# A change to a kernel

A Trainium2 kernel in raw Bass. Each change is traced through the code before it is run; then its result is given, and at the end why.

## The inputs

From the reference program:

~~~python
kernel_name = 'mk_decoder_preln_d2_seqx_r8_51af06'
~~~

The reference program's inputs, by name, type and shape:

~~~text
x: float32 [32, 128, 128]
ctx_1024: float32 [32, 128, 128]
itok_S_0_31: int32 [128]
L0_attn_W_DQ: float32 [64, 8]
L0_attn_W_UQ: float32 [8, 64]
L0_attn_W_DKV: float32 [128, 8]
L0_attn_W_UKV: float32 [16, 128]
L0_attn_W_QR: float32 [64, 8]
L0_attn_W_KR: float32 [64, 8]
L0_attn_W_O: float32 [8, 8]
L0_attn_q_norm_w: float32 [8]
L0_attn_k_norm_w: float32 [8]
L0_xattn_Wq: float32 [128, 128]
L0_xattn_Wkv: float32 [128, 16]
L0_xattn_Wc: float32 [128, 128]
L0_ffn_wf: float32 [128, 128]
L0_ffn_uf: float32 [128, 128]
L0_ffn_bf: float32 [128]
L0_ffn_wi: float32 [128, 128]
L0_ffn_ui: float32 [128, 128]
L0_ffn_bi: float32 [128]
L0_ffn_wc: float32 [128, 128]
L0_ffn_uc: float32 [128, 128]
L0_ffn_bc: float32 [128]
L0_ffn_wo: float32 [128, 128]
L0_ffn_uo: float32 [128, 128]
L0_ffn_bo: float32 [128]
L0_ffn_in_c: float32 [128]
L1_attn_Wq: float32 [128, 128]
L1_attn_bq: float32 [128]
L1_attn_Wk: float32 [128, 128]
L1_attn_bk: float32 [128]
L1_attn_Wv: float32 [128, 128]
L1_attn_bv: float32 [128]
L1_attn_Wp: float32 [128, 128]
L1_attn_bp: float32 [128]
L1_attn_Wo: float32 [128, 128]
L1_attn_bo: float32 [128]
L1_attn_u: float32 [1, 16, 1, 8]
L1_attn_v: float32 [1, 16, 1, 8]
L1_ffn_w_gate: float32 [16, 128]
L1_ffn_w1_e: float32 [16, 64, 128]
L1_ffn_w3_e: float32 [16, 64, 128]
L1_ffn_w2_e: float32 [16, 128, 64]
L1_ffn_w1_s: float32 [128, 128]
L1_ffn_w3_s: float32 [128, 128]
L1_ffn_w2_s: float32 [128, 128]
~~~

## The kernel

This version passes the check below. Parts that the changes do not touch are left out, as marked.

~~~python
from contextlib import ExitStack
import concourse.bass as bass
from concourse import mybir
F32 = mybir.dt.float32
BF16 = mybir.dt.bfloat16
I32 = mybir.dt.int32
ALU = mybir.AluOpType
ACT = mybir.ActivationFunctionType
AX = mybir.AxisListType
NB, S, D = 32, 128, 128
H, HD = 16, 8
R, PT = 4, 4
GW = 32
LN_EPS = 1e-5
# ... lines 15 to 17 left out
STACK, USED = 64, 48
# ... lines 19 to 23 left out
C_ID, C_CAUSAL, C_HEAD, C_REP, C_SIN = 0, 128, 256, 272, 400
C_TIE_G, C_TIE_E, C_PARTS = 528, 544, 800
C_END = 802
EX, FW = 16, 64
# ... lines 28 to 30 left out
def wait(eng, sem, count):
    if isinstance(count, int) and count <= 0:
        return
    eng.wait_ge(sem, count)
# ... lines 35 to 37 left out
def body_pairs(eng, body, tail=1):
# ... lines 39 to 46 left out
def body_quads(eng, body, tail=1):
# ... lines 48 to 64 left out
def decoder(nc, t, out):
    with ExitStack() as ctx:
        def sb(name, shape, dt=F32):
            return ctx.enter_context(nc.sbuf_tensor(name, shape, dt))
        def sems(prefix, names):
            return [ctx.enter_context(nc.semaphore(f"{prefix}_{n}")) for n in names.split()]
        X = sb("X", [S, NB, D])
        consts = sb("consts", [128, C_END])
        ident = consts[:, C_ID:C_ID + 128]
        identb = sb("identb", [128, 128], BF16)
        causal4 = sb("causal4", [128, PT, 128], BF16)
# ... lines 76 to 78 left out
        stats = sb("stats", [S, 6])
        meanvar = sb("meanvar", [S, 2])
        carrier = sb("carrier", [1, 1])
        vareps = sb("vareps", [S, 1])
        rstd = sb("rstd", [S, 1])
        minus_half = sb("minus_half", [S, 32])
        xn = sb("xn", [S, 1, D])
        xnT = sb("xnT", [D, S])
        squares = sb("squares", [S, 2 * H, HD])
# ... lines 88 to 92 left out
        kn2 = sb("kn2", [S, H, HD])
        qT = sb("qT", [128, 2, H // 2, S], BF16)
        kT = sb("kT", [128, 2, H // 2, S], BF16)
# ... lines 96 to 98 left out
        probs = sb("probs", [S, 2, PT, S])
        probsT = sb("probsT", [S, 2, PT, S])
# ... lines 101 to 117 left out
        stacks = sb("stacks", [S, 3, H, STACK], BF16)
        staged = sb("staged", [S, 3, H, HD])
        rest = sb("rest", [S, H, HD])
        KEYS = 192
        ctxT = sb("ctxT", [D, NB, S])
        w_qx = sb("w_qx", [D, D])
        w_kv = sb("w_kv", [D, 2 * HD])
        w_kvx = sb("w_kvx", [D, 2, STACK // HD, HD])
        w_cx = sb("w_cx", [D, D])
# ... lines 127 to 130 left out
        key_rest = sb("key_rest", [128, KEYS])
        kstack = sb("kstack", [128, 4, KEYS], BF16)
        v8 = sb("v8", [S, 4, 3, GW])
        wx = sb("wx", [D, 4, D])
        uc = sb("uc", [D, 4, D])
# ... lines 136 to 138 left out
        bias3_top = sb("bias3_top", [3, 3, D], BF16)
        bias3_rest = sb("bias3_rest", [3, 3, D])
        bias3_parts = sb("bias3_parts", [128, 3, D], BF16)
        part_marks = sb("part_marks", [3, 2])
# ... lines 143 to 150 stand in the diff
        wqkv = sb("wqkv", [D, 3, D])
        w_p = sb("w_p", [D, D])
        w_o1 = sb("w_o1", [D, D])
        bias_rows = sb("bias_rows", [S, 7, D])
# ... lines 155 to 158 left out
        pos_rows = sb("pos_rows", [S, 2, H, S + 1])
        pos_score = sb("pos_score", [S, 2, H, S])
        summed = sb("summed", [S, 2, PT, S])
        topmost = sb("topmost", [S, 2, PT])
# ... lines 163 to 175 stand in the diff
        shiftedT = seqT[:, 16:24, :].rearrange("k a s -> k (a s)").bitcast(BF16).rearrange("k (a t s) -> k a t s", a=2, t=H // 2)
        w_gate = sb("w_gate", [D, EX])
# ... lines 178 to 184 stand in the diff
        top = sb("top", [S, 4, 4, 2, 2])
        pair_hi, pair_lo = top[:, :, :, 0, :], top[:, :, :, 1, :]
        best = sb("best", [S, 2, 4, 4])
        group_score = sb("group_score", [S, 4, 4])
# ... lines 189 to 192 left out
        scores_space = pos_score[:, :, :, :].rearrange("s a h k -> s (a h k)")
        expert_gt = scores_space[:, 0:1024].rearrange("s (k e f) -> s k e f", k=4, e=EX)
        expert_eq = scores_space[:, 1024:2048].rearrange("s (k e f) -> s k e f", k=4, e=EX)
        expert_rank = sb("expert_rank", [S, 4, EX])
        chosen = sb("chosen", [S, 4, EX])
        total = sb("total", [S, 4])
        combine = sb("combine", [S, 4, EX])
# ... lines 200 to 205 left out
        ld = Phase()
        [ld.x, ld.w, ld.c, ld.b, ld.g, ld.d, ld.e, ld.f] = sems("ld", "x w c b g d e f")
        k0 = Phase()
        [k0.zero, k0.ones, k0.half, k0.kvzero, k0.wqx, k0.cast, k0.qnws, k0.qkw, k0.fold, k0.carry, k0.mask] = sems(
            "k0", "zero ones half kvzero wqx cast qnws qkw fold carry mask")
        A = Phase()
        [A.proj, A.sq, A.ms, A.mse, A.rr, A.qn, A.qtop, A.kn1, A.kn2, A.kn, A.ktop, A.split, A.hs, A.v,
         A.qT_ps, A.qT, A.kT_ps, A.kT, A.s, A.mx, A.nm, A.again_ps, A.again, A.s2, A.p, A.o, A.on,
         A.x] = sems(
            "a", "proj sq ms mse rr qn qtop kn1 kn2 kn ktop split hs v qT_ps qT kT_ps kT s mx nm again_ps again s2 p o "
            "on x")
        norm = sems("norm", "stats aggr var rstd xn xnT_ps xnT")
        def share_norm(q, base):
# ... lines 219 to 221 left out
        way_back = sems("back", "oT oT_ps rec")
# ... lines 223 to 232 left out
        [B.proj, B.q, B.kv, B.split, B.ks, B.vT_ps, B.v, B.qT_ps, B.qT, B.s, B.mx, B.nm, B.again_ps, B.again,
         B.s2, B.s2b, B.p, B.pb, B.o, B.on, B.aT_ps, B.aT, B.y, B.x] = sems(
            "b", "proj q kv split ks vT_ps v qT_ps qT s mx nm again_ps again s2 s2b p pb o on aT_ps aT y "
# ... lines 236 to 243 left out
        probs_sum = probs
        C = Phase()
        [C.g, C.g2, C.f, C.c, C.keep, C.fresh, C.cell, C.zero_cell, C.scaled, C.padded, C.z, C.h, C.hT_ps, C.x] = sems(
            "c", "g g2 f c keep fresh cell zero_cell scaled padded z h hT_ps x")
# ... lines 248 to 252 left out
        P = Phase()
        [P.proj, P.q, P.split, P.v, P.bias, P.qT_ps, P.qT, P.kT_ps, P.kT,
         P.e, P.es, P.s, P.add, P.less, P.p, P.pT_ps, P.o, P.on, P.aT_ps, P.aT,
         P.y, P.x, P.bqs, P.zeroed, P.pos, P.shift, P.padded, P.parts] = sems(
            "d", "proj q split v bias qT_ps qT kT_ps kT e es s add less p pT_ps o "
            "on aT_ps aT y x bqs zeroed pos shift padded parts")
        P.skewed, P.placed = sems("d_skewed", "0 1 2 3"), sems("d_placed", "0 1 2 3")
# ... lines 260 to 265 left out
        P.weights, P.out_free, P.attn_free = P.p, P.on, P.aT_ps
        P.score_bank = quads[0:2]
        P.prob_bank, P.out_bank, P.ln_bank, P.pos_bank, P.head_bank = bank[2:4], bank[4], bank[5], bank[6], bank[7]
# ... lines 269 to 275 stand in the diff
        ORDER = [0, 1, 2, 3, 4, 5, 6, 7]
        BACK = [(4, 5), (5, 6), (6, 8), (0, 4)]
# ... lines 278 to 284 stand in the diff
            wait(dve, q.aggr, prev)
            for k in range(4):
                last = dve.bn_stats(stats4[:, k, :], X[:, at(4 * g + k), :])
            last.then_inc(q.stats, 1)
        def ln_group_second(dve, q, g, par):
            prev = g + q.base
            wait(dve, q.stats, prev + 1)
            wait(dve, q.xn, prev - 1)
            wait(dve, q.var, prev)
            dve.memset(carrier[0:1, :], 0.0)
            for k in range(4):
                last = dve.bn_aggr(meanvar4[:, par, k, :], stats4[:, k, :])
            last.then_inc(q.aggr, 1)
            wait(dve, q.aggr, prev + 1)
            wait(dve, q.rstd, prev - 1)
            dve.tensor_scalar(vareps4[:, at(4 * g, 4)].unsqueeze(2), meanvar4[:, par, :, 1:2], LN_EPS, None, ALU.add).then_inc(q.var, 1)
        def ln_group_stats(dve, q, g, par):
            ln_group_first(dve, q, g)
            ln_group_second(dve, q, g, par)
        def ln_group_rstd(pool, q, g):
            wait(pool, q.var, q.base + g + 1)
            wait(pool, q.xn, q.base + g - 1)
            pool.tensor_tensor(out=rstd4[:, at(4 * g, 4)], in0=vareps4[:, at(4 * g, 4)], in1=minus_half[:, 0:4], op=ALU.pow).then_inc(q.rstd, 1)
        def ln_group_apply(dve, q, g, par):
            wait(dve, q.rstd, q.base + g + 1)
            wait(dve, q.xnT_ps, q.base + g)
            for k in range(4):
                last = dve.tensor_scalar(xn4[:, k:k + 1, :], X[:, at(4 * g + k), :], meanvar4[:, par, k, 0:1], rstd4[:, at(4 * g + k)],
                                         ALU.subtract, ALU.mult)
# ... lines 314 to 355 stand in the diff
            wait(act, E.xnT_ps, E.base + g + 1)
            if g >= NB // 8:
                wait(act, P.s, (NB - 3 + g - NB // 8) * R)
            act.activation(seqT[:, 4 * slot:4 * slot + 4, :], E.ln_banks[g % 2].rearrange("d (b s) -> d b s", b=4), ACT.Copy).then_inc(E.xnT, 1)
        def turn_group(pe, q, n):
            wait(pe, q.xn, q.base + n + 1)
            wait(pe, q.xnT, q.base + n)
            for k in range(4):
                last = pe.transpose(q.ln_bank[:, k * S:(k + 1) * S], xn4[:, k, :], ident)
            last.then_inc(q.xnT_ps, 1)
        F = Phase()
        [F.cast, F.gate, F.scores, F.route, F.ties, F.split, F.cT_ps, F.cT, F.h1, F.h3, F.silu, F.gated, F.a,
         F.y, F.x, F.spread, F.zeroed] = sems(
            "f", "cast gate scores route ties split cT_ps cT h1 h3 silu gated a y x spread zeroed")
        share_norm(F, 3 * NB + NB // 2)
        F.h1_bank, F.h3_bank = bank[0:2], bank[2:4]
        F.combine_bank, F.y_bank, F.ln_bank, F.gate_bank = bank[4], bank[5], bank[6], bank[7]
# ... lines 373 to 377 left out
        [done.out] = sems("done", "out")
        block = ctx.enter_context(nc.Block())
        def ln_stats(dve, q, b, prev):
            prev = prev + q.base
            wait(dve, q.aggr, prev)
            dve.bn_stats(stats[:, :], X[:, at(b), :]).then_inc(q.stats, 1)
            wait(dve, q.stats, prev + 1)
            wait(dve, q.xn, prev)
            wait(dve, q.var, prev)
            dve.memset(carrier[0:1, :], 0.0)
            dve.bn_aggr(meanvar[:, :], stats[:, :]).then_inc(q.aggr, 1)
            wait(dve, q.aggr, prev + 1)
            wait(dve, q.rstd, prev)
            dve.tensor_scalar(vareps[:, :], meanvar[:, 1:2], LN_EPS, None, ALU.add).then_inc(q.var, 1)
        def turn_xn(pe, q, n, free, free_count):
            wait(pe, q.xn, q.base + n + 1)
            wait(pe, free, free_count)
            pe.transpose(q.ln_bank[:, 0:S], xn[:, 0, :], ident).then_inc(q.xnT_ps, 1)
        def save_xnT(act, q, n, dst, free, free_count):
            wait(act, q.xnT_ps, q.base + n + 1)
            wait(act, free, free_count)
            act.activation(dst, q.ln_bank[:, 0:S], ACT.Copy).then_inc(q.xnT, 1)
        def split_heads(pool, which, slots, sem, count, begin):
            src, stack = staged[:, which, :, :], stacks[:, which, :, :].rearrange("s h (t d) -> s h t d", d=HD)
            def part(i):
                first, n, step = slots[i]
# ... lines 404 to 416 left out
        def part_slots(which, slots, i):
            first, n, step = slots[i]
            return stacks[:, which, :, :].rearrange("s h (t d) -> s h t d", d=HD)[:, :, first:first + (n - 1) * step + 1:step, :]
        def first_part(act, which, slots, src, sem):
            n = slots[0][1]
            act.activation(part_slots(which, slots, 0), src.unsqueeze(2).broadcast_to([S, H, n, HD]), ACT.Copy).then_inc(sem, 1)
        def other_parts(dve, which, slots, sem, count):
# ... lines 424 to 427 left out
            dve.tensor_copy(part_slots(which, slots, 1), rest[:, :, :].unsqueeze(2).broadcast_to([S, H, n, HD])).then_inc(sem, 1)
# ... lines 429 to 431 left out
        def turn_stack(pe, q, which, sem, to=None):
# ... lines 433 to 446 left out
        def turn_attn(pe, q, n):
            wait(pe, q.on, n + 1)
            wait(pe, q.aT, n)
            pe.transpose(q.attn_space, attn[:, 0, :, :].rearrange("s h d -> s (h d)"), ident).then_inc(q.aT_ps, 1)
# ... lines 451 to 462 left out
        def ln_rstd(pool, q, n):
            wait(pool, q.var, q.base + n + 1)
            wait(pool, q.xn, q.base + n)
            pool.tensor_tensor(out=rstd[:, :], in0=vareps[:, :], in1=minus_half[:, 0:1], op=ALU.pow).then_inc(q.rstd, 1)
        def ln_apply(dve, q, b, n):
            wait(dve, q.rstd, q.base + n + 1)
            wait(dve, q.xnT_ps, q.base + n)
            dve.tensor_scalar(xn[:, :, :], X[:, at(b), :], meanvar[:, 0:1], rstd[:, 0:1],
                              ALU.subtract, ALU.mult).then_inc(q.xn, 1)
        def row_max(dve, q, n, r):
            wait(dve, q.summed, n * R + r + 1)
# ... lines 474 to 479 left out
            dve.tensor_reduce(out, scores, AX.X, ALU.max, negate=True).then_inc(q.mx, 1)
# ... lines 481 to 493 left out
        def save_probsT(dve, q, n, r):
            wait(dve, q.pT_ps, n * R + r + 1)
            wait(dve, q.o, n * R + r - 1)
            dve.tensor_copy(probsT[:, r % 2, :, :].rearrange("s p k -> s (p k)"), q.prob_bank[r % 2]).then_inc(q.pT, 1)
# ... lines 498 to 507 left out
        def save_outT(act, q, n):
            wait(act, q.o, (n + 1) * R)
            wait(act, q.oT_ps, q.first + n)
            act.activation(outT[:, :, :].rearrange("k r s -> k (r s)"), q.out_bank, ACT.Copy).then_inc(q.oT, 1)
        def turn_out(pe, q, n):
            wait(pe, q.oT, q.first + n + 1)
# ... lines 514 to 516 left out
        def normalise(dve, q, n, denominators=None):
            turned = q.out_bank.rearrange("s (h k) -> s h k", h=H)
            wait(dve, q.oT_ps, q.first + n + 1)
# ... lines 520 to 522 left out
            wait(dve, q.rec, q.first + n + 1)
# ... lines 524 to 539 left out
        LOADS_F = 9 * 16
        @block.sync
        def _(sp):
            sp.dma_start(consts[:, :], t["consts"]).then_inc(ld.c, 16)
            for dst, src in [(w_dq, t["L0_attn_W_DQ"]), (w_uqT, t["L0_attn_W_UQ"]),
# ... lines 545 to 549 left out
                sp.dma_start(dst[:, :], src).then_inc(ld.w, 16)
            for dst, src in [(w_qx[:, :], t["L0_xattn_Wq"]), (w_cx[:, :], t["L0_xattn_Wc"])]:
                sp.dma_start(dst, src).then_inc(ld.b, 16)
            sp.dma_start(w_kv[:, :], t["L0_xattn_Wkv"]).then_inc(ld.b, 16)
            sp.dma_start(ctxT[:, :, :], t["ctx_1024"]).then_inc(ld.b, 16)
            for i, name in enumerate(["wf", "wi", "wc", "wo"]):
                sp.dma_start(wx[:, i, :], t["L0_ffn_" + name]).then_inc(ld.g, 16)
            for i, name in enumerate(["uf", "ui", "uc", "uo"]):
                sp.dma_start(uc[:, i, :], t["L0_ffn_" + name]).then_inc(ld.g, 16)
            for i, name in enumerate(["bf", "bi", "bc", "bo"]):
                sp.dma_start(gate_bias[:, i:i + 1], t["L0_ffn_" + name].rearrange("(m a) -> m a", a=1)).then_inc(ld.g, 16)
            for i, name in enumerate(["bf", "bi", "bc"]):
                sp.dma_start(bias3[:, i, :], t["L0_ffn_" + name].partition_broadcast(3)).then_inc(ld.g, 16)
            sp.dma_start(cell0[:, :], t["L0_ffn_in_c"].rearrange("(m a) -> m a", a=1)).then_inc(ld.g, 16)
            for i, name in enumerate(["Wq", "Wk", "Wv"]):
                sp.dma_start(wqkv[:, i, :], t["L1_attn_" + name]).then_inc(ld.d, 16)
            sp.dma_start(w_p[:, :], t["L1_attn_Wp"]).then_inc(ld.d, 16)
            sp.dma_start(w_o1[:, :], t["L1_attn_Wo"]).then_inc(ld.d, 16)
            for i, name in enumerate(["bq", "u", "v", "bk", "bv", "bp", "bo"]):
# ... lines 569 to 571 left out
                sp.dma_start(bias_rows[:, i, :], row.partition_broadcast(S)).then_inc(ld.d, 16)
            sp.dma_start(itok[0:1, :], t["itok_S_0_31"].rearrange("(a s) -> a s", a=1)).then_inc(ld.e, 16)
            sp.dma_start(w_gate[:, :], t["L1_ffn_w_gate"]).then_inc(ld.f, 16)
            for dst, name in [(w_up1, "w1"), (w_up3, "w3")]:
                sp.dma_start(dst[:, 0:TILES - 1, :].rearrange("h t m -> h (t m)"),
                             t[f"L1_ffn_{name}_e"].rearrange("h e f -> h (e f)")).then_inc(ld.f, 16)
                sp.dma_start(dst[:, TILES - 1, :], t[f"L1_ffn_{name}_s"]).then_inc(ld.f, 16)
            pairs = t["L1_ffn_w2_e"].rearrange("f (t p) h -> p f t h", p=2)
            for p in range(2):
                sp.dma_start(w_down[p * FW:(p + 1) * FW, 0:TILES - 1, :], pairs[p]).then_inc(ld.f, 16)
            sp.dma_start(w_down[:, TILES - 1, :], t["L1_ffn_w2_s"]).then_inc(ld.f, 16)
            sp.wait_ge(ld.e, 16)
            sp.wait_ge(A.x, NB)
            for chunk in (2, 3):
# ... lines 586 to 595 stand in the diff
                sp.sem_inc(k0.carry, 1)
                wait(sp, P.placed[r], 16 * (n - 1))
                sp.sem_inc(k0.carry, 1)
                sp.dma_start(skew[par][heads].rearrange("h (i c) -> i h c", i=S), pos_rows[:, par, heads, :]).then_inc(P.skewed[r], 16)
            def read_shifted(n, par, r):
# ... lines 601 to 607 left out
                sp.dma_start(pos_score[:, par, heads, :], skew[par][heads, S:S * (S + 1)].rearrange("h (i j) -> i h j", i=S))\
# ... lines 609 to 618 left out
                write_rows(n, par, 2)
                read_shifted(n, par, 0)
                write_rows(n, par, 3)
                read_shifted(n, par, 1)
# ... lines 623 to 634 stand in the diff
                             y_chunk[i % 4]).then_inc(E.written[i % 4], 16)
            for written in E.written:
                sp.wait_ge(written, 16 * (NB + CHUNKS // 4))
            for i in range(4):
                first, last = BACK[i]
                sp.dma_start(yT[:, 4 * first:4 * last, :], y_rows[:, 4 * first:4 * last, :]).then_inc(E.back[i], 16)
            for g in range(NG):
                sp.wait_ge(F.x, g + 1)
                sp.dma_start(out[4 * g:4 * g + 4].rearrange("b s d -> s b d"), X[:, 4 * g:4 * g + 4, :]).then_inc(done.out, 16)
            sp.wait_ge(done.out, 16 * NG)
        @block.gpsimd
        def _(pool):
            pool.dma_start(X[:, :, :], t["x"].rearrange("b s d -> s b d")).then_inc(ld.x, 16)
            pool.memset(stacks[:, :, :, :], 0.0).then_inc(k0.zero, 1)
            pool.wait_ge(k0.zero, 1)
            pool.memset(stacks[:, KEY, :, MAX_SLOT:MAX_SLOT + 2], 1.0).then_inc(k0.zero, 1)
# ... lines 651 to 653 left out
            pool.memset(minus_half[:, :], -0.5).then_inc(k0.half, 1)
            pool.memset(w_kvx[:, :, :, :], 0.0).then_inc(k0.kvzero, 1)
# ... lines 656 to 662 left out
            pool.memset(pos_rows[:, :, :, 0:1], 0.0).then_inc(P.zeroed, 1)
            pool.wait_ge(k0.half, 1)
            def rms_rsqrt(n, par, i):
                wait(pool, A.mse, n + 1)
                wait(pool, A.qn if i == 0 else A.kn1, n - 1)
                pool.tensor_tensor(out=rr[:, par, i * H:(i + 1) * H], in0=ms_eps[:, i * H:(i + 1) * H],
                                   in1=minus_half[:, 0:H], op=ALU.pow).then_inc(A.rr, 1)
# ... lines 670 to 707 left out
            def cross_attention():
# ... lines 709 to 713 left out
                def key_top_2(n):
                    wait(pool, B.ks, 4 * n + 2)
                    pool.sem_inc(k0.carry, 1)
                    pool.tensor_copy(key_top[:, :], key_rest[:, :]).then_inc(B.ks, 1)
# ... lines 718 to 748 left out
                pool.memset(spreadb[:, :, :], 0.0).then_inc(F.zeroed, 1)
                pool.memset(parts3[:, :, :], 0.0).then_inc(F.zeroed, 1)
                body_quads(pool, body)
            cross_attention()
            def recurrence():
                pool.wait_ge(B.x, NB)
                ln_group_rstd(pool, C, 0)
                with pool.Fori(1, STEP_GROUPS) as g:
                    ln_group_rstd(pool, C, g)
            recurrence()
            def relative_attention():
                def output_bias(n):
                    wait(pool, P.xn, P.base + n + 1)
                    pool.tensor_tensor(out=X[:, at(n), :], in0=X[:, at(n), :], in1=bias_rows[:, 6:7, :], op=ALU.add)\
# ... lines 763 to 778 left out
                pool.wait_ge(ld.d, LOADS_D)
                pool.wait_ge(P.zeroed, 1)
# ... lines 781 to 787 left out
                ln_rstd(pool, P, 3)
                output_bias(3)
                body_pairs(pool, body, tail=2)
# ... lines 791 to 797 stand in the diff
            def experts():
                by_expert = [S, 4, EX, EX]
                lower_e = consts[:, C_TIE_E:C_TIE_E + EX * EX].rearrange("s (a e f) -> s a e f", a=1, e=EX)\
# ... lines 801 to 810 left out
                ln_group_rstd(pool, F, 0)
                ln_group_rstd(pool, F, 1)
                with pool.Fori(1, NG - 1) as g:
                    ln_group_rstd(pool, F, g + 1)
# ... lines 815 to 818 left out
        def _(dve):
            dve.wait_ge(ld.c, 16)
            dve.wait_ge(ld.w, LOADS)
            dve.tensor_copy(identb[:, :], ident).then_inc(k0.cast, 1)
            dve.tensor_copy(causal4[:, :, :], consts[:, C_CAUSAL:C_CAUSAL + S].unsqueeze(1).broadcast_to([S, PT, S])).then_inc(k0.cast, 1)
            dve.wait_ge(k0.mask, 1)
            dve.tensor_copy(causalT4[:, :, :], A.key_bank.bitcast(BF16)[:, 0:S].unsqueeze(1).broadcast_to([S, PT, S])).then_inc(k0.mask, 1)
# ... lines 826 to 840 left out
            def rms_sum(n):
                wait(dve, A.sq, n + 1)
                wait(dve, A.mse, n)
                dve.tensor_reduce(ms[:, :], squares[:, :, :], AX.X, ALU.add).then_inc(A.ms, 1)
# ... lines 845 to 847 left out
            def query(n, par, four):
# ... lines 849 to 851 left out
                dve.tensor_tensor(staged[:, par, :, :], projected[:, four, 0, :, :],
                                  rr[:, par, 0:H].unsqueeze(2).broadcast_to([S, H, HD]), ALU.mult).then_inc(A.qn, 1)
# ... lines 854 to 859 left out
            def key_1(n, par, four):
                wait(dve, A.rr, 2 * n + 2)
                wait(dve, A.kn2, n)
                dve.tensor_tensor(kn1[:, :, :], projected[:, four, 1, :, :],
                                  rr[:, par, H:2 * H].unsqueeze(2).broadcast_to([S, H, HD]), ALU.mult).then_inc(A.kn1, 1)
            def key_2(n):
                wait(dve, A.kn1, n + 1)
                wait(dve, A.kn, n)
                dve.tensor_tensor(kn2[:, :, :], kn1[:, :, :], qkw[:, :, :].broadcast_to([S, H, HD]), ALU.mult).then_inc(A.kn2, 1)
            def key_3(n, four):
                wait(dve, A.kn2, n + 1)
                wait(dve, A.ktop, n)
                dve.tensor_tensor(staged[:, KEY, :, :], kn2[:, :, :], projected[:, four, 2, :, :], ALU.add).then_inc(A.kn, 1)
            def largest(n, par, r):
# ... lines 874 to 876 left out
                first = head(r, 0)
                dve.tensor_reduce(rowmax[:, par, first:first + 2 * PT - 1:2], A.max_bank[r % 2].rearrange("s (p k) -> s p k", p=PT),
                                  AX.X, ALU.max, negate=True).then_inc(A.mx, 1)
            def place_max(n, par):
# ... lines 881 to 883 left out
                dve.tensor_copy(top, rowmax[:, par, :].unsqueeze(2)).then_inc(A.nm, 1)
                wait(dve, A.nm, 2 * n + 1)
                dve.tensor_tensor(low, rowmax[:, par, :].unsqueeze(2), top, ALU.subtract).then_inc(A.nm, 1)
# ... lines 887 to 912 left out
            dve.wait_ge(ld.x, 16)
# ... lines 914 to 1020 left out
            def recurrence():
                def cell(s):
                    wait(dve, C.f, s + 1)
                    dve.scalar_tensor_tensor(out=keep[:, :], in0=gates[:, 0, :], scalar=1.0, in1=cell2[:, :],
                                             op0=ALU.add, op1=ALU.mult).then_inc(C.keep, 1)
# ... lines 1026 to 1031 left out
                dve.wait_ge(ld.g, LOADS_C)
                dve.tensor_scalar(uc[:, 0:2, :], uc[:, 0:2, :], 0.25, None, ALU.mult).then_inc(C.scaled, 1)
                dve.tensor_scalar(uc[:, 2:4, :], uc[:, 2:4, :], 0.5, None, ALU.mult).then_inc(C.scaled, 1)
                dve.tensor_scalar(wx[:, 0:2, :], wx[:, 0:2, :], 0.5, None, ALU.mult).then_inc(C.scaled, 1)
                dve.memset(ones3[:, :], 1.0).then_inc(C.scaled, 1)
                dve.tensor_tensor(part_marks[:, 0:1], ident[0:3, 1:2], ident[0:3, 2:3], ALU.add).then_inc(C.scaled, 1)
                dve.tensor_scalar(bias3[:, 0:2, :], bias3[:, 0:2, :], 0.5, None, ALU.mult).then_inc(C.scaled, 1)
                dve.wait_ge(C.scaled, 6)
                dve.tensor_scalar(part_marks[:, 1:2], ident[0:3, 2:3], -1.0, None, ALU.mult).then_inc(C.scaled, 1)
# ... lines 1041 to 1077 left out
                dve.wait_ge(ld.d, LOADS_D)
# ... lines 1079 to 1090 left out
                dve.memset(stacks[:, Q, :, USED:USED + 3], 1.0).then_inc(P.bqs, 1)
# ... lines 1092 to 1097 left out
                dve.tensor_reduce(ms[:, 0:H], kn1[:, :, :], AX.X, ALU.add).then_inc(P.shift, 1)
# ... lines 1099 to 1106 left out
                for i in range(3):
                    dve.wait_ge(P.shift, 2 * (i + 1))
                    dve.tensor_copy(stacks[:, K, :, USED + i:USED + i + 1], ms[:, 0:H].unsqueeze(2)).then_inc(P.shift, 1)
                    if i < 2:
                        dve.wait_ge(P.shift, 2 * i + 3)
                        dve.tensor_tensor(ms[:, 0:H].unsqueeze(2), ms[:, 0:H].unsqueeze(2),
                                          stacks[:, K, :, USED + i:USED + i + 1], ALU.subtract).then_inc(P.shift, 1)
# ... lines 1114 to 1124 left out
                def residual_h(g, par):
                    wait(dve, C.hT_ps, g + 1)
                    dve.tensor_tensor(X[:, at(4 * g, 4), :], X[:, at(4 * g, 4), :],
# ... lines 1128 to 1130 left out
            def relative_attention():
# ... lines 1132 to 1138 left out
                def add_max(n, par, r):
# ... lines 1140 to 1144 left out
                    for p in range(PT):
                        last = dve.tensor_tensor_reduce(summed[:, r % 2, p, :], P.score_bank[r % 2][:, p, :], pos_score[:, par, r * PT + p, :],
                                                        1.0, -3.0e38, ALU.add, ALU.max, topmost[:, r % 2, p:p + 1])
                    last.then_inc(P.add, 1)
                def take_max(n, r):
                    wait(dve, P.add, n * R + r + 1)
                    dve.tensor_tensor(summed[:, r % 2, :, :], summed[:, r % 2, :, :],
                                      topmost[:, r % 2, :].unsqueeze(2).broadcast_to([S, PT, S]), ALU.subtract).then_inc(P.less, 1)
                def body(b, par, left):
                    later = not isinstance(b, int) or b > 0
                    take_max(b, 1)
                    if left >= 4:
# ... lines 1157 to 1168 stand in the diff
                    take_max(b, 2)
                    add_max(b, par, 3)
                    take_max(b, 3)
                    if left >= 1:
                        add_max(b + 1, 1 - par, 0)
# ... lines 1174 to 1187 stand in the diff
                norm(0)
                residual_h(2, 0)
                residual_h(3, 1)
                norm(1)
# ... lines 1192 to 1200 left out
                take_max(0, 0)
                add_max(0, 0, 1)
                body_pairs(dve, body, tail=2)
                normalise(dve, P, NB - 1)
# ... lines 1205 to 1214 stand in the diff
                    slot = in_group_slots(g)
                    dve.wait_ge(E.back[[0, 1, 2, 2, 3, 3, 3, 3][g]], 16 * (NB + 1))
                    dve.tensor_tensor(X[:, 4 * g:4 * g + 4, :], X[:, 4 * g:4 * g + 4, :], yT[:, 4 * slot:4 * slot + 4, :], ALU.add).then_inc(E.x, 1)
                return add_rows
            add_rows = position_weights()
            def experts():
# ... lines 1221 to 1232 left out
                by_expert = [S, 4, EX, EX]
                lower_e = consts[:, C_TIE_E:C_TIE_E + EX * EX].rearrange("s (a e f) -> s a e f", a=1, e=EX).broadcast_to(by_expert)
                lower_g = consts[:, C_TIE_G:C_TIE_G + 16].rearrange("s (a g h) -> s a g h", a=1, g=4).broadcast_to(by_group)
                allowed = group_rank[:, :, :].unsqueeze(3).broadcast_to(by_group)
                scores_g = scores4[:, :, :].rearrange("s k (g e) -> s k g e", g=4)
                flat = masked[:, :, :, :].rearrange("s k g e -> s k (g e)")
                part = [parts3[:, :, i * EX:(i + 1) * EX] for i in range(3)]
                ROUTE = [
# ... lines 1241 to 1247 left out
                    tt(group_gt[:, :, :, :], gscore.unsqueeze(2).broadcast_to(by_group), gscore.unsqueeze(3).broadcast_to(by_group), ALU.is_gt),
# ... lines 1249 to 1283 left out
                def tile(g, gpar, k):
# ... lines 1285 to 1288 left out
                    if k < TILES - 1:
# ... lines 1290 to 1292 left out
                        wait(dve, F.spread, routed + 1)
# ... lines 1294 to 1337 left out
        def _(act):
            def square_heads(n):
                wait(act, A.proj, n + 1)
                wait(act, A.ms, n)
                act.activation(squares[:, :, :].rearrange("s h d -> s (h d)"), A.proj_bank[:, 0:2 * D], ACT.Square).then_inc(A.sq, 1)
# ... lines 1343 to 1413 left out
            def cross_attention():
# ... lines 1415 to 1426 left out
                def save_v(n, four):
# ... lines 1428 to 1430 left out
                    for half in range(2):
                        rows = slice(half * STACK, (half + 1) * STACK)
# ... lines 1433 to 1656 left out
        def _(pe):
# ... lines 1658 to 1778 left out
            def cross_attention():
# ... lines 1780 to 1808 left out
                def score(n, par, four, r):
# ... lines 1810 to 1813 left out
                    for p in range(PT):
                        half = p % 2
                        rows = slice(half * STACK, half * STACK + USED)
# ... lines 1817 to 1819 left out
                def moving(par, r):
                    half, first = (r % 2) * STACK, head(r, 0) // 2
# ... lines 1822 to 1829 left out
                def score_sums(n, par, four, j):
                    wait(pe, B.pb, 2 * n + j)
                    pe.sem_inc(k0.carry, 1)
                    for half in range(2):
                        rows = slice(half * STACK, (half + 1) * STACK)
# ... lines 1835 to 1971 left out
            def relative_attention():
# ... lines 1973 to 1991 left out
                def position_free(n, r):
                    wait(pe, P.qT, n + 1)
                    wait(pe, P.es, n * R + r)
                def score_free(n, r):
                    if r == 0:
                        wait(pe, P.kT, n + 1)
# ... lines 1998 to 2073 left out
                pe.wait_ge(ld.d, LOADS_D)
# ... lines 2075 to 2115 left out
                turn_attn(pe, P, NB - 1)
                output(pe, P, NB - 1, w_o1[:, :])
            relative_attention()
            def position_weights():
# ... lines 2120 to 2129 stand in the diff
                        last = pe.matmul(E.y_bank[i % 2][a * NB:(a + 1) * NB, c * D:(c + 1) * D], seqT[:, :, 16 * chunk + j],
                                         matrix(chunk, j), start=True, stop=True)
                    last.then_inc(E.mm, 1)
                pe.wait_ge(E.xnT, E.base + NB // 4)
                pe.wait_ge(P.x, NB)
                for i, chunk in enumerate(ORDER):
                    multiply(i, chunk)
            position_weights()
            def experts():
                def gate(g, gpar):
                    wait(pe, F.xnT, F.base + g + 1)
                    wait(pe, F.cT, g)
                    for k in range(4):
                        last = pe.matmul(F.gate_bank[:, k * EX:(k + 1) * EX], xT[:, gpar, k, :], w_gate[:, :], start=True, stop=True)
# ... lines 2144 to 2159 left out
                def spread_weights(g, gpar, k):
# ... lines 2161 to 2163 left out
                    pe.matmul(F.combine_bank, spreadb[:, k, :], combineT[:, gpar, :, :].rearrange("e b s -> e (b s)"),
                              start=True, stop=True).then_inc(F.spread, 1)
# ... lines 2166 to 2198 left out
                pe.wait_ge(ld.f, LOADS_F)
                pe.wait_ge(F.cast, 1)
# ... lines 2201 to 2255 left out
~~~

## The check

Each version is built for the chip and then run in the instruction-level simulator with its race detector on. The run must end, and the outputs must be finite and agree with the reference within bounds. A version can fail by a data race, a semaphore race, a deadlock, NaN or inf, wrong values, a read of memory that it has not written, or a refusal by the build. The simulator fills memory that was never written with NaN and refuses most reads of bytes that still belong to an earlier tile.

## Change 1, to the kernel above

~~~diff
--- before.py
+++ after.py
@@ -143,8 +143,8 @@
         qkv_parts = sb("qkv_parts", [128, 3, D], BF16)
         ones3 = sb("ones3", [128, S], BF16)
         cell2 = sb("cell2", [D, S])
-        gates = sb("gates", [D, 3, S])
-        keep = sb("keep", [D, S])
+        gates_and_keep = sb("gates_and_keep", [D, 4, S])
+        gates, keep = gates_and_keep[:, 0:3, :], gates_and_keep[:, 3, :]
         fresh = sb("fresh", [D, S])
         seqT = sb("seqT", [D, NB, S])
         hidden = sb("hidden", [D, 2, 4, S])
@@ -163,13 +163,14 @@
         skew = [nc.dram_tensor(f"skew{i}", (H, S * (S + 1)), F32, kind="Internal").ap() for i in range(2)]
         stats4 = sb("stats4", [S, 4, 6])
         meanvar4 = sb("meanvar4", [S, 2, 4, 2])
+        meanvar8 = sb("meanvar8", [S, NB // 4, 4, 2])
         vareps4 = sb("vareps4", [S, NB])
         rstd4 = sb("rstd4", [S, NB])
         xn4 = sb("xn4", [S, 4, D])
         itok = sb("itok", [1, S], I32)
         yT = sb("yT", [D, NB, S])
         y_chunk = [hidden[:, 0, :, :], hidden[:, 1, :, :]] + [
-            qT[:, i, :, :].rearrange("k t s -> k (t s)").bitcast(F32).rearrange("k (c o) -> k c o", c=4) for i in range(2)]
+            kT[:, i, :, :].rearrange("k t s -> k (t s)").bitcast(F32).rearrange("k (c o) -> k c o", c=4) for i in range(2)]
         projected = yT[:, 0:16, :].rearrange("s (a w) (h d) -> s a w h d", a=4, h=H)
         causalT4 = yT[:, 16:18, :].rearrange("s a k -> s (a k)").bitcast(BF16).rearrange("s (p k) -> s p k", p=PT)
         keysT = seqT[:, 0:16, :].rearrange("k a s -> k (a s)").bitcast(BF16).rearrange("k (a t s) -> k a t s", a=4, t=H // 2)
@@ -178,7 +179,7 @@
         w_up1 = sb("w_up1", [D, TILES, 128])
         w_up3 = sb("w_up3", [D, TILES, 128])
         w_down = sb("w_down", [128, TILES, D])
-        spread = probs[0:3 * EX, :, :, :].rearrange("e a p k -> e (a p) k")
+        spread = summed[0:3 * EX, :, :, :].rearrange("e a p k -> e (a p) k")
         spreadb = sb("spreadb", [128, TILES - 1, 128], BF16)
         xT = summed[:, :, :, :]
         scores4 = sb("scores4", [S, 4, EX])
@@ -269,7 +270,7 @@
         P.shared_v, P.stacked = None, True
         P.attn_space, P.y_space = P.ln_bank[:, 128:128 + S], P.ln_bank[:, 256:256 + D]
         E = Phase()
-        [E.early, E.late5, E.late6, E.late7, E.mm, E.ev, E.x] = sems("e", "early late5 late6 late7 mm ev x")
+        [E.early, E.late6, E.late7, E.mm, E.ev, E.x] = sems("e", "early late6 late7 mm ev x")
         E.written = P.skewed
         E.back = P.placed
         CHUNKS = 8
@@ -278,7 +279,7 @@
         y_rows = nc.dram_tensor("y_rows", (S, NB, D), F32, kind="Internal").ap()
         share_norm(E, 3 * NB + NB // 4)
         E.ln_banks = [P.head_bank, P.pos_bank]
-        E.xn_spaces = [xn4, wx]
+        E.xn_spaces = [xn4, wx, uc, gates_and_keep, hidden[:, 0, :, :], hidden[:, 1, :, :], probsT[:, 0, :, :], summed[:, 0, :, :]]
         E.y_bank = bank[0:2]
         def ln_group_first(dve, q, g):
             prev = g + q.base
@@ -314,42 +315,58 @@
             last.then_inc(q.xn, 1)
         def in_group_slots(g):
             return (g + NB // 8) % (NB // 4)
-        EARLY_CHUNKS = 5
+        EARLY = 103
         dead_rows = [wblk[:, :, :, :].rearrange("s a h d -> s (a h d)"), k3T[:, :, :].rearrange("s a k -> s (a k)"),
                      kstack[:, :, :].rearrange("s a k -> s (a k)").bitcast(F32), v8[:, :, :, :].rearrange("s a b g -> s (a b g)"),
-                     squares[:, :, :].rearrange("s h d -> s (h d)")]
-        dead_places = [rows[:, i * D:(i + 1) * D] for rows, n in zip(dead_rows, (4, 4, 3, 3, 2)) for i in range(n)]
+                     squares[:, :, :].rearrange("s h d -> s (h d)"), probs[:, :, :, :].rearrange("s a p k -> s (a p k)"),
+                     qT[:, :, :, :].rearrange("k a t s -> k (a t s)").bitcast(F32), kn2[:, :, :].rearrange("s h d -> s (h d)"),
+                     key_rest[:, :], w_qx[:, :], w_cx[:, :], causal4[:, :, :].rearrange("s p k -> s (p k)").bitcast(F32),
+                     w_kvx[:, :, :, :].rearrange("d a b h -> d (a b h)")]
+        dead_places = [rows[:, i * D:(i + 1) * D] for rows, n in zip(dead_rows, (4, 4, 3, 3, 2, 8, 8, 1, 1, 1, 1, 2, 1)) for i in range(n)]
         late_rows = pos_rows[:, :, :, :].rearrange("s a h k -> s (a h k)")
+        assert len(dead_places) == EARLY - 2 * NB
         def matrix(chunk, j):
-            if chunk < 2:
-                return ctxT[:, 16 * chunk + j, :]
-            if chunk < 4:
-                return yT[:, 16 * (chunk - 2) + j, :]
-            if chunk == 4:
-                return dead_places[j]
-            if chunk < 7:
-                first = (16 * (chunk - 5) + j) * D
-                return late_rows[:, first:first + D]
-            return pos_score[:, 0, j, :]
+            i = 16 * chunk + j
+            if i < NB:
+                return ctxT[:, i, :]
+            if i < 2 * NB:
+                return yT[:, i - NB, :]
+            if i < EARLY:
+                return dead_places[i - 2 * NB]
+            return late_rows[:, (i - EARLY) * D:(i - EARLY + 1) * D]
         def chosen_layer(eng, chunk, j):
             return eng.value_load(itok[0:1, 16 * chunk + j:16 * chunk + j + 1], min_val=0, max_val=NB - 1)
         def fetch(eng, chunk, j, layer, sem):
             eng.dma_start(matrix(chunk, j), t["ctx_1024"][:, at(layer), :].rearrange("d a o -> d (a o)")).then_inc(sem, 16)
         def stats_in_tail(dve, g):
+            n = E.base + g
             wait(dve, P.x, 4 * g + 4)
-            ln_group_stats(dve, E, g, g % 2)
+            wait(dve, E.aggr, n)
+            for k in range(4):
+                last = dve.bn_stats(stats4[:, k, :], X[:, 4 * g + k, :])
+            last.then_inc(E.stats, 1)
+            wait(dve, E.stats, n + 1)
+            wait(dve, E.var, n)
+            dve.memset(carrier[0:1, :], 0.0)
+            for k in range(4):
+                last = dve.bn_aggr(meanvar8[:, g, k, :], stats4[:, k, :])
+            last.then_inc(E.aggr, 1)
+            wait(dve, E.aggr, n + 1)
+            dve.tensor_scalar(vareps4[:, 4 * g:4 * g + 4].unsqueeze(2), meanvar8[:, g, :, 1:2], LN_EPS, None, ALU.add).then_inc(E.var, 1)
+        def rstd_in_tail(pool, g):
+            wait(pool, E.var, E.base + g + 1)
+            pool.tensor_tensor(out=rstd4[:, 4 * g:4 * g + 4], in0=vareps4[:, 4 * g:4 * g + 4], in1=minus_half[:, 0:4], op=ALU.pow).then_inc(E.rstd, 1)
         def apply_in_tail(eng, g):
             wait(eng, E.rstd, E.base + g + 1)
-            wait(eng, E.xnT_ps, E.base + g - 1)
             for k in range(4):
-                last = eng.tensor_scalar(E.xn_spaces[g % 2][:, k:k + 1, :], X[:, 4 * g + k:4 * g + k + 1, :], meanvar4[:, g % 2, k, 0:1],
+                last = eng.tensor_scalar(E.xn_spaces[g][:, k:k + 1, :], X[:, 4 * g + k:4 * g + k + 1, :], meanvar8[:, g, k, 0:1],
                                          rstd4[:, 4 * g + k:4 * g + k + 1], ALU.subtract, ALU.mult)
             last.then_inc(E.xn, 1)
         def turn_in_tail(pe, g):
             wait(pe, E.xn, E.base + g + 1)
             wait(pe, E.xnT, E.base + g - 1)
             for k in range(4):
-                last = pe.transpose(E.ln_banks[g % 2][:, k * S:(k + 1) * S], E.xn_spaces[g % 2][:, k, :], ident)
+                last = pe.transpose(E.ln_banks[g % 2][:, k * S:(k + 1) * S], E.xn_spaces[g][:, k, :], ident)
             last.then_inc(E.xnT_ps, 1)
         def save_in_tail(act, g):
             slot = in_group_slots(g)
@@ -586,10 +603,10 @@
                 for j in range(16):
                     fetch(sp, chunk, j, chosen_layer(sp, chunk, j), E.early)
             sp.wait_ge(B.x, NB)
-            for chunk in (4, 0, 1):
-                for j in range(16):
-                    fetch(sp, chunk, j, chosen_layer(sp, chunk, j), E.early)
             sp.dma_start(spread[:, :, :], t["spread"].rearrange("k (t m) -> k t m", t=TILES - 1)).then_inc(ld.f, 16)
+            for i in [*range(NB), *range(2 * NB, EARLY)]:
+                fetch(sp, i // 16, i % 16, chosen_layer(sp, i // 16, i % 16), E.early)
+            late_layers = {i: chosen_layer(sp, i // 16, i % 16) for i in range(EARLY, S)}
             def write_rows(n, par, r):
                 heads = slice(r * PT, (r + 1) * PT)
                 wait(sp, P.es, n * R + r + 1)
@@ -623,12 +640,8 @@
             body_quads(sp, shift_positions)
             read_shifted(NB - 1, 1, 2)
             read_shifted(NB - 1, 1, 3)
-            late = {5: E.late5, 6: E.late6, 7: E.late7}
-            for chunk in (5, 6, 7):
-                if chunk == 7:
-                    sp.wait_ge(P.add, (NB - 1) * R)
-                for j in range(16):
-                    fetch(sp, chunk, j, chosen_layer(sp, chunk, j), late[chunk])
+            for i in range(EARLY, S):
+                fetch(sp, i // 16, i % 16, late_layers[i], E.late6 if i < 7 * 16 else E.late7)
             for i, chunk in enumerate(ORDER):
                 sp.wait_ge(E.ev, i + 1)
                 sp.dma_start(y_rows[16 * chunk:16 * chunk + 16].rearrange("(c a) b o -> (a b) c o", a=4),
@@ -791,7 +804,7 @@
             relative_attention()
             def position_weights():
                 for g in range(NB // 4):
-                    ln_group_rstd(pool, E, g)
+                    rstd_in_tail(pool, g)
                     if g < NB // 4 - 1:
                         apply_in_tail(pool, g)
             position_weights()
@@ -1157,12 +1170,12 @@
                         ln_stats(dve, P, b + 4, b + 4)
                     if left == 3:
                         stats_in_tail(dve, 0)
+                        stats_in_tail(dve, 1)
                     if left == 2:
-                        stats_in_tail(dve, 1)
+                        stats_in_tail(dve, 2)
+                        stats_in_tail(dve, 3)
                     if left == 1:
-                        stats_in_tail(dve, 2)
-                    if left == 0:
-                        stats_in_tail(dve, 5)
+                        stats_in_tail(dve, 4)
                     if later:
                         normalise(dve, P, b - 1)
                     add_max(b, par, 2)
@@ -1174,14 +1187,15 @@
                         take_max(b + 1, 0)
                         add_max(b + 1, 1 - par, 1)
                     if left == 1:
-                        stats_in_tail(dve, 3)
-                        stats_in_tail(dve, 4)
-                    if left == 0:
+                        stats_in_tail(dve, 5)
                         stats_in_tail(dve, 6)
                     if later:
                         residual_y(dve, P, b - 1)
                     if left >= 4:
                         ln_apply(dve, P, b + 4, b + 4)
+                dve.wait_ge(ld.f, LOADS_F)
+                dve.wait_ge(F.zeroed, 2)
+                dve.tensor_copy(spreadb[0:3 * EX, :, :], spread[:, :, :]).then_inc(F.cast, 1)
                 residual_h(0, 0)
                 residual_h(1, 1)
                 dve.wait_ge(C.x, 1)
@@ -1205,10 +1219,6 @@
                 residual_y(dve, P, NB - 1)
             relative_attention()
             def position_weights():
-                dve.wait_ge(ld.e, 16)
-                dve.wait_ge(ld.f, LOADS_F)
-                dve.wait_ge(F.zeroed, 2)
-                dve.tensor_copy(spreadb[0:3 * EX, :, :], spread[:, :, :]).then_inc(F.cast, 1)
                 stats_in_tail(dve, NB // 4 - 1)
                 apply_in_tail(dve, NB // 4 - 1)
                 def add_rows(g):
@@ -2120,10 +2130,11 @@
                 for g in range(4, NB // 4):
                     turn_in_tail(pe, g)
                 def multiply(i, chunk):
-                    if chunk < EARLY_CHUNKS:
-                        wait(pe, E.early, 16 * 16 * EARLY_CHUNKS)
-                    else:
-                        wait(pe, [E.late5, E.late6, E.late7][chunk - EARLY_CHUNKS], 16 * 16)
+                    wait(pe, E.early, 16 * EARLY)
+                    if chunk == 6:
+                        wait(pe, E.late6, 16 * (7 * 16 - EARLY))
+                    if chunk == 7:
+                        wait(pe, E.late7, 16 * 16)
                     wait(pe, E.ev, i - 1)
                     for j in range(16):
                         a, c = j % 4, j // 4
~~~

### Trace

1. Hunks in order.
 - `gates` and `keep` become views of one tile `gates_and_keep`.
 - `meanvar8` is new, and `y_chunk` 2 and 3 move from `qT` to `kT`.
 - `spread` moves from `probs` to `summed`, and `E.late5` goes.
 - `E.xn_spaces` grows to eight places, the last two being `probsT[:, 0]` and `summed[:, 0]`.
 - `EARLY = 103`, with new `dead_places` and a new `matrix`.
 - `stats_in_tail` and `apply_in_tail` are rewritten, `rstd_in_tail` is new, and the wait on `E.xnT_ps` is removed.
 - SP loads `spread` before the fetches and takes the late indices early.
 - DVE statistics move earlier, and so does the `spreadb` cast.
 - PE waits are changed in `multiply`.

2. Shapes. `gates_and_keep` is [D,4,S]: `gates` is 0:3 and `keep` is the 2-D slice 3, the same sizes as before. `meanvar8` is 8*4*2 fp32, 256 bytes per partition. Growth is small and the total cannot be formed.

3. Places. 4+4+3+3+2+8+8+1+1+1+1+2+1 = 39, and 103-64 = 39, so the assertion holds. `qT` has 2*8*128 bf16 = 1024 fp32, eight matrices. `causal4` has 512 bf16 = 256 fp32, two. `w_kvx` has 2*8*8 = 128, one. The late part has 25 matrices, 3200 of the 4128 elements of `late_rows`. All are in bounds.

4. Fetch counts. Chunks 2 and 3 give 32, the new loop 32+39 = 71, together 103, so `E.early` ends at 1648 = 16*EARLY. Late: i=103..111 is 9 fetches, and the PE waits for 16*(112-103) = 144. i=112..127 is 16, and the wait is 256. Each wait is for the whole total, so partial DMA increments cannot satisfy it early.

5. Does a late fetch overwrite `pos_rows` while a DMA reads it? The last `read_shifted` calls come first in SP order and follow the `P.skewed` round trip. That is the same tile and the same point at which chunks 5 and 6 were fetched. The old chunk 7 needed a `P.add` wait because it used `pos_score`; that tile is no longer a target, so the removed wait guards nothing.

6. `spread` in `summed`. SP issues it after `sp.wait_ge(B.x, NB)`. DVE waits for `ld.f` at 144: `w_gate` 1, up weights 4, down weights 3, spread 1, total 9, nine times 16. `F.zeroed` 2 comes from Pool before its cross-attention loop. The cast then precedes `take_max(0, 0)` and `body_pairs` on DVE, the engine that writes `summed`. No cycle arises, since SP reaches the load before any P-phase wait.

7. The index loads: `late_layers` keeps 25 loaded values on SP across its loops. The Trainium skill does not say how many registers a sequencer has. This stays a small risk of a refusal.

8. Norm counts. E.base = 104 = 32+32+8+32. Group 0 runs at left=3, after the last P statistics at left=4. Order is 0,1 | 2,3 | 4, 5,6 | 7, so `E.aggr` and `E.var` advance by one per group. `wait(dve, P.x, 4*g+4)` for g=6 wants 28. At left=1, b=30, `residual_y` of 28 has already been issued at b=29, so DVE does not wait on its own future work. `vareps4`, `rstd4` and `meanvar8` have a slot per group, so dropping the old reuse waits is sound for them.

9. Where Pool now writes. `apply_in_tail(pool, g)` for g = 0..6 waits only for `E.rstd` at 104+g+1. That comes from Pool itself after `E.var`, which DVE raises in `stats_in_tail`. Groups 0 to 5 go to `xn4`, `wx`, `uc`, `gates_and_keep` and both halves of `hidden`. The recurrence uses these, and its output is added by `residual_h` before or near the loop start. `turn_in_tail` reads the same per-group place after `E.xn`.

10. Group 6 goes to `probsT[:, 0, :, :]`. Is that tile free then? `stats_in_tail(dve, 6)` runs in the body of b=30, after `add_max(31, 0)`, `take_max(31, 0)` and `add_max(31, 1)`. Its only progress gate is `P.x` >= 28. At that point batches 30 and 31 have not finished attention: `take_max` for r=1..3 of 31 is still to come.

11. Does the P phase use `probsT`? `save_probsT` names `q.prob_bank[r % 2]` and writes `probsT[:, r % 2, :, :]`. The printed phase that sets a `prob_bank` is P, with `P.prob_bank = bank[2:4]`, and P has `P.pT_ps`, `P.p` and `P.o`. The attend lines are left out. The diff agrees with live use: it collects single 128-column scraps such as `kn2` and `key_rest` for matrices, takes all of `probs`, and leaves `probsT` alone for that purpose.

12. Run the last batch by hand. For n=31, r=0 and r=2 use half 0 of `probsT`; the r=2 fill follows `take_max(31, 2)`, in the DVE body of b=31. Pool can write group 6 into the same half from the end of b=30. Neither `P.p`, `P.o` nor `P.x` >= 32 is waited for in `rstd_in_tail` or `apply_in_tail`. The removed wait on `E.xnT_ps` of group 5 had also tied the old Pool apply to PE work placed after the last output, since groups from 4 up are turned there. Nothing printed orders the two writers or the PE read of the weights.

13. Compare group 7: DVE writes `summed[:, 0]` only after `P.x` >= 32, past the last use of the logits. That gate is what group 6 lacks.

14. `y_chunk` in `kT` is filled only after the multiplies, whose PE part waits for `P.x` at NB, so its place is free. The early use of `qT`, `causal4` and `kn2` as matrix space depends on left-out P lines and cannot be judged.

15. Weighing: counts and shapes agree. The strongest fault is Pool's group 6 write to `probsT[:, 0]` against the P phase's last batches, an unordered access on any schedule if P uses the tile as the printed names indicate. The forecast is a data race, with left-out call sites as the main doubt.

Verdict before the run: it fails with a data race (chance of passing: 36 in 100).

### Result

The version failed with a data race.

~~~text
RaceCondition: Single-core race (core 0)
WRITE(probsT) without proper synchronization with prior op READ(probsT) which is PE instruction #8685, but this WRITE is only synchronized with PE instructions through #8648.
Prior Instruction I-16137 :  PE Matmult wait:S[d_on]>=31 out=[dt.float32@psum_set+2048:[[4096, 32], [1, 128]]] in=[dt.float32@probsT_set:[[1024, 128], [1, 128]], dt.float32@values_set+1536:[[2048, 128], [1, 32]]] start_tensor_calc=True stop_tensor_calc=True tile_size=(128, 32) tile_position=(0, 0) 
Current Instruction I-3567 :  PL TensorScalarPtr wait:S[norm_rstd]>=111 out=[dt.float32@probsT_set:[[1024, 128], [1, 128]]] in=[dt.float32@X_set+3072:[[4096, 128], [1, 128]], dt.float32@meanvar8_set+48:[[64, 128], [1, 1]], dt.float32@rstd4_set+24:[[32, 128], [1, 1]]] op0=AluOpType.subtract reverse0=False op1=AluOpType.mult reverse1=False apply_transpose=False is_tensor_scalar_addr=False is_scalar_tensor_tensor=False is_tensor_tensor_scan=False negate_second_output=False 
~~~

## Trying a fix

Step 12 found this fault. The Pool write waiting for `norm_rstd` 111 is group 6 (104 + 6 + 1); the PE read waiting for `d_on` 31 belongs to batch 31. Group 6 must wait for `P.x` at `NB`; its place can then stay.

~~~diff
--- before.py
+++ after.py
@@ -359,4 +359,6 @@
         def apply_in_tail(eng, g):
             wait(eng, E.rstd, E.base + g + 1)
+            if g == NB // 4 - 2:
+                wait(eng, P.x, NB)
             for k in range(4):
                 last = eng.tensor_scalar(E.xn_spaces[g][:, k:k + 1, :], X[:, 4 * g + k:4 * g + k + 1, :], meanvar8[:, g, k, 0:1],
~~~

`P.x` reaches 32 only after the last output, so every attention read of `probsT` is ordered before Pool's write. Pool has left its attention work by then, and group 6 is turned after the PE's own attention work, so no cycle is seen. No space or count changes. Groups 0 to 5 use places last needed by the recurrence. A second fault in left-out uses of `kT` or in the later expert phase remains the main risk. Chance of passing: 85 in 100.

The patched version passed the check.

The run confirms the fault and the added wait; the patched version was not run on a chip. That `P.x` follows the last output rests on lines left out, the bodies of `residual_y` and `output`; the passing run agrees with it. The patch cures the race but adds more order than needed: group 6 now also waits for the last projection and residual, an overlap given up. "Group 6 must wait for `P.x`" is too strong: `P.o` at `NB * R`, the count in `save_outT`, would likely do, or a place outside the attention's buffers.

## Why change 1 failed

The deciding rule is in the Trainium skill, page "Trainium Architecture — The Big Picture": engines run independently, and unsynchronised access to one memory is a real hazard. In the kernel before the change, group 6 went to `xn4`, outside the attention's buffers, and `apply_in_tail` also waited for `E.xnT_ps`. A chip could multiply normalised rows as attention weights.

The trace in hindsight. The forecast of a data race was right, and steps 10 to 12 decided it.

Step 10, "Its only progress gate is `P.x` >= 28", is false: DVE program order behind `add_max(31, 1)` gates it too. That is still short of the last output of batch 31.

Step 12, "wait on `E.xnT_ps` of group 5", is false: for g=6 the count was 104+6-1 = 109, reached by group 4. The tie to late PE work still held, since group 4 is turned there.

Step 11 inferred the live use of `probsT` from `save_probsT` and the bank names, since the attend lines are left out; the message confirms the live use. The doubts in steps 7 and 14, index registers and the early use of `qT`, `causal4` and `kn2`, are settled for the check by the patched version, which keeps them.

To carry over. When a change sends a later phase's output into an earlier phase's buffer, find that buffer's last use, read or write, in the last batch and check that the writer's wait chain reaches it, rather than an earlier stage of the same batch.
